# A change to a kernel

A Trainium2 kernel in raw Bass. Each change is traced through the code before it is run; then its result is given, and at the end why.

## The inputs

From the reference program:

~~~python
kernel_name = 'mk_conv_preact_d4_conv_nchw256_r2_007c32'
~~~

The reference program's inputs, by name, type and shape:

~~~text
x: float32 [2, 128, 48, 48]
L0_conv_pw_w: float32 [128, 128]
L0_conv_off_w: float32 [18, 128]
L0_conv_off_b: float32 [18]
L0_conv_dw_w: float32 [128, 3, 3]
L1_conv_w1: float32 [32, 128]
L1_conv_b1: float32 [32]
L1_conv_gamma: float32 [32]
L1_conv_beta: float32 [32]
L1_conv_w2: float32 [6272, 32]
L1_conv_b2: float32 [6272]
L2_conv_w_om: float32 [27, 128, 3, 3]
L2_conv_b_om: float32 [27]
L2_conv_w_dc: float32 [128, 128, 3, 3]
L2_conv_b_dc: float32 [128]
L3_conv_Wq: float32 [128, 128]
L3_conv_Wk: float32 [128, 128]
L3_conv_Wv: float32 [128, 128]
L3_conv_Wo: float32 [128, 128]
~~~

## The kernel

This version passes the check below. Parts that the changes do not touch are left out, as marked.

~~~python
from contextlib import ExitStack
import numpy as np
import concourse.bass as bass
from concourse import mybir
F32 = mybir.dt.float32
BF16 = mybir.dt.bfloat16
I32 = mybir.dt.int32
ALU = mybir.AluOpType
ACT = mybir.ActivationFunctionType
AX = mybir.AxisListType
B, C, H, W = 2, 128, 48, 48
S = H * W
# ... lines 13 to 15 left out
CH = ROWS * W
NCH = S // CH
BANK = 512
K2 = 9
# ... lines 20 to 26 left out
TILES = S // 128
PARTS = 2
SLOTS = 3
TSLOTS = 2
LAG2 = 2
GROUPS = 3
# ... lines 33 to 37 left out
ALL_TILES = B * TILES
# ... lines 39 to 43 left out
NA = 4
RP = NA * RED
RING7 = 5
LAG = 3
HEADS, HD = 8, 16
NH = B * HEADS
KT = S // 128
QC = CH
NQC = S // QC
CHUNKS = NH * NQC
CT = 4
BATCHES = CHUNKS // CT
WPB = KT // 2
# ... lines 57 to 60 left out
LEAD = (CT + 1) * WPC
WARM = LEAD // 9
ROWS_WARM = (29, 47, 65, 83)
# ... lines 64 to 71 stand in the diff
K_PARTS = (0, 1, 2, 0, 1, 0)
# ... lines 73 to 78 stand in the diff
    def link(self, ins):
        self.count += 1
        ins.then_inc(self.sem, 1)
        self.eng.wait_ge(self.sem, self.base + self.count)
# ... lines 83 to 98 stand in the diff
    chain.link(nc.vector.tensor_tensor(t["msq"][:, :], t["mv"][:, :, 0], t["mv"][:, :, 0], ALU.mult))
    nc.vector.tensor_tensor(t["mv"][:, :, 1], t["mv"][:, :, 1], t["msq"][:, :], ALU.add).then_inc(s["stats"], 1)
    dve.wait_ge(s["means"], 1)
    chain.link(nc.vector.tensor_copy(t["gm"][:, :, :].rearrange("p b e -> p (b e)"), t["ps"][:, 0, 0:2 * B]))
    chain.link(nc.vector.tensor_tensor(t["msq"][:, :], t["gm"][:, :, 0], t["gm"][:, :, 0], ALU.mult))
    nc.vector.tensor_tensor(t["var"][:, :], t["gm"][:, :, 1], t["msq"][:, :], ALU.subtract).then_inc(s["var"], 1)
    dve.wait_ge(s["std"], 1)
    chain.link(nc.vector.reciprocal(t["rstd"][:, :], t["std"][:, :]))
    for b in range(B):
        write(b, t["gm"][:, b, 0:1], t["rstd"][:, b:b + 1]).then_inc(s["norm"], 1)
def norm_tensor(nc, pe, s, t):
    pe.wait_ge(s["stats"], 1)
    nc.tensor.matmul(t["ps"][:, 0, 0:2 * B], t["gavg"][:, :], t["mv"][:, :, :].rearrange("p b e -> p (b e)"),
                     start=True, stop=True).then_inc(s["means"], 1)
# ... lines 113 to 118 stand in the diff
SAMPLE_SEMS = GN_SEMS + ("zeroed pw_mm image off_mm offs tok_mm tok ot_mm mask chain index table0 table1 "
                         "gap gaps gather00 gather01 gather02 gather10 gather11 gather12 gather20 gather21 gather22 "
                         "first_corner partial summed turned_mm turned out_mm added diag passed")
def sampling_layer(nc, g, modulated):
    with ExitStack() as ctx:
        def sb(name, shape, dt=F32):
            return ctx.enter_context(nc.sbuf_tensor(f"l{2 * modulated}_{name}", shape, dt))
        s = semaphores(ctx, nc, f"l{2 * modulated}", SAMPLE_SEMS)
        t = g
        ps = g["ps"]
# ... lines 129 to 138 left out
        turned = sb("turned", [128, TSLOTS, K2 * 128])
        if modulated:
# ... lines 141 to 143 left out
            mk = sb("mk", [128, B, TILES * K2])
            wk, offw, offb = g["w_dc"], g["w_om"], g["b_om"]
        else:
            wts = sb("wts", [128, ALL_TILES * K2 * 4])
            idx = sb("idx", [128, ALL_TILES * K2], I32)
            corner = sb("corner", [128, SLOTS, K2, 4 * 128])
            corners = [corner[:, slot, :, :] for slot in range(SLOTS)]
# ... lines 151 to 156 stand in the diff
        from_row = [tb.rearrange("r (c one) -> (r c) one", one=1) for tb in table]
        if modulated:
            g["table2"] = from_row[1]
        tiles = TILES if modulated else ALL_TILES
        gather = [[s[f"gather{slot}{gr}"] for gr in range(GROUPS)] for slot in range(SLOTS)]
        filled = [s["table0"], s["table1"]]
        with nc.Block() as block:
            @block.gpsimd
            def _(pool):
                nc.gpsimd.memset(gap, 0.0).then_inc(s["gap"], 1)
                nc.gpsimd.memset(img[:, :, :], 0.0).then_inc(s["zeroed"], 1)
                def fetch(i, gr):
                    b, slot = i // TILES, i % SLOTS
                    if i >= SLOTS:
                        pool.wait_ge(s["summed"], (i - SLOTS) * GROUPS + gr + 1)
                        pool.sem_inc(s["passed"], 1)
                    for k in range(gr * GK, (gr + 1) * GK):
# ... lines 174 to 181 stand in the diff
                    for gr in range(GROUPS):
                        fetch(i, gr)
            @block.sync
            def _(sp):
                if not modulated:
                    load_first(sp, g)
                sp.wait_ge(s["gap"], 1)
                for b in range(B):
                    sp.dma_start(table[b][0:GUARD, :], gap).then_inc(s["gaps"], 16)
                    sp.dma_start(table[b][QN:TROWS, :], gap).then_inc(s["gaps"], 16)
# ... lines 192 to 194 left out
                for b, part in [(b, part) for b in range(B) for part in range(PARTS)]:
                    sp.wait_ge(s["tok"], b * QT // 4 + -(-(part + 1) * QT // (4 * PARTS)))
# ... lines 197 to 202 left out
                if not modulated:
                    sp.wait_ge(g["rest_loaded"], 16 * (len(CONSTS) - FIRST))
                for b in range(B):
                    sp.wait_ge(filled[b], 16 * len(COPIES) * PARTS)
# ... lines 207 to 216 stand in the diff
                        for r in range(NCH):
                            n = b * NCH + r
# ... lines 219 to 222 left out
                    for q in range(QT // 4):
                        n = b * (QT // 4) + q
# ... lines 225 to 230 stand in the diff
                        nc.scalar.activation(offc[:, b, rd, :], ps[0:OT * RO, 2 + n % 2, 0:CH],
                                             ACT.Identity, bias=offb[:, 0:1]).then_inc(s["offs"], 1)
                    if modulated:
                        act.wait_ge(s["ot_mm"], b + 1)
                        nc.scalar.activation(
                            mk[:, b, :].rearrange("p (a t k) -> p a t k", a=ROUNDS, k=K2),
                            ps[:, 6:8, 0:RT * RO].rearrange("p a (t r) -> p a t r", r=RO)[:, :, :, 2 * K2:3 * K2],
                            ACT.Sigmoid).then_inc(s["mask"], 1)
                act.wait_ge(s["gaps"], 16 * 2 * B)
                act.wait_ge(s["index"], B)
                def first_corner(i):
                    slot = i % SLOTS
                    if i >= SLOTS:
                        act.wait_ge(s["turned_mm"], i - SLOTS + 1)
                    for gr in range(GROUPS):
                        act.wait_ge(gather[slot][gr], 16 * GK * (i // SLOTS + 1))
                        for k in range(gr * GK, (gr + 1) * GK):
                            w = (i * K2 + k) * 4
                            ins = nc.scalar.activation(samp[:, slot, k, :], corners[slot][:, k, 0:128],
# ... lines 250 to 263 left out
            def _(dve):
                if modulated:
                    def write(b, mean, rstd):
                        dve.wait_ge(s["zeroed"], 1)
                        return nc.vector.tensor_scalar(
                            img[:, b, PW + 1:PW + 1 + H * PW].rearrange("p (r w) -> p r w", w=PW)[:, :, 0:W],
                            g["x"][:, b * S:(b + 1) * S].rearrange("p (r w) -> p r w", w=W),
                            mean, rstd, ALU.subtract, ALU.mult)
                else:
# ... lines 273 to 279 stand in the diff
                        last = nc.vector.tensor_scalar(wk[:, k, :], g["ident"][:, :], g["dw"][:, k:k + 1], None,
                                                       ALU.mult)
# ... lines 282 to 312 left out
                def sum_corners(i):
                    slot = i % SLOTS
# ... lines 315 to 325 left out
                def add(i):
                    dve.wait_ge(s["out_mm"], i + 1)
                    xt = g["x"][:, i * 128:(i + 1) * 128]
                    if modulated:
                        ins = nc.vector.scalar_tensor_tensor(xt, ps[:, 6 + i % 2, 0:128], g["b_dc"][:, 0:1], xt,
                                                             ALU.add, ALU.add)
                    else:
                        ins = nc.vector.tensor_tensor(xt, ps[:, 6 + i % 2, 0:128], xt, ALU.add)
                    ins.then_inc(s["added"], 1)
                def stats(i):
# ... lines 336 to 338 left out
                for i in range(tiles + LAG2 + 1):
# ... lines 340 to 343 left out
                    if 0 <= i - LAG2 - 1:
                        stats(i - LAG2 - 1)
            @block.tensor
# ... lines 347 to 353 stand in the diff
                        for r in range(NCH):
                            n = b * NCH + r
# ... lines 356 to 359 left out
                        pe.wait_ge(s["image"], (b + 1) * NCH)
                    for q in range(QT // 4):
# ... lines 362 to 364 left out
                        for j in range(4):
                            at = (4 * q + j) * 128
# ... lines 367 to 372 stand in the diff
                            pe.wait_ge(s["offs"], n - 1)
                        for k in range(taps):
# ... lines 375 to 402 left out
                def combine(i):
                    pe.wait_ge(s["turned"], i + 1)
                    if i >= 2:
                        pe.wait_ge(s["added"], i - 1)
                    for k in range(K2):
                        last = nc.tensor.matmul(ps[:, 6 + i % 2, 0:128], wk[:, k, :],
                                                turned[:, i % TSLOTS, k * 128:(k + 1) * 128],
# ... lines 410 to 419 stand in the diff
    with ExitStack() as ctx:
        def sb(name, shape, dt=F32):
            return ctx.enter_context(nc.sbuf_tensor(f"l1_{name}", shape, dt))
        s = semaphores(ctx, nc, "l1", INV_SEMS)
        ps = g["ps"]
# ... lines 425 to 430 left out
        scale = sb("scale", [RP, 1])
# ... lines 432 to 448 left out
        with nc.Block() as block:
# ... lines 450 to 464 left out
            def _(act):
                norm_scalar(nc, act, s, g)
                for c in range(CHS):
                    act.wait_ge(s["red_mm"], c + 1)
                    nc.scalar.activation(red[:, c * CH:(c + 1) * CH], ps[0:RP, c % 2, 0:CH], ACT.Identity,
                                         bias=g["b1"][:, 0:1]).then_inc(s["red"], 1)
# ... lines 471 to 473 left out
                def relu(c):
                    part = red[:, c * CH:(c + 1) * CH]
# ... lines 476 to 490 left out
            def _(dve):
                def write(b, mean, rstd):
                    return nc.vector.tensor_scalar(inside(b), g["x"][:, b * S:(b + 1) * S]
                                                   .rearrange("p (r w) -> p r w", w=W),
                                                   mean, rstd, ALU.subtract, ALU.mult)
# ... lines 496 to 509 left out
                def multiply(row):
                    ky = row % K7
                    slot = row % RING7
# ... lines 513 to 535 left out
            def _(pe):
# ... lines 537 to 543 left out
                def weights(row, taps, sem):
# ... lines 545 to 547 left out
                    for kx in taps:
                        j, half = kx % NA, kx // NA
# ... lines 550 to 554 left out
                def add(row, sums):
# ... lines 556 to 574 left out
                for row in range(ALL_ROWS + LAG + 1):
# ... lines 576 to 585 left out
                        weights(row, range(NA, K7), "b_mm")
                    if q > 0 and q % K7:
# ... lines 588 to 594 stand in the diff
    def __init__(self):
        self.st, self.ab = {}, {}
# ... lines 597 to 641 left out
def proj_of(w):
    n = 2 * (w - PROJ_AT)
    return range(2 * NCH + n, 2 * NCH + n + 2) if 0 <= n < 2 * NCH else ()
# ... lines 645 to 647 left out
def attention_layer(nc, g, out):
    with ExitStack() as ctx:
        def sb(name, shape, dt=F32):
            return ctx.enter_context(nc.sbuf_tensor(f"l3_{name}", shape, dt))
        s = semaphores(ctx, nc, "l3", ATT_SEMS)
# ... lines 653 to 659 stand in the diff
        ks = sb("ks", [KROWS + MROWS, 2, S], BF16)
        ka = sb("ka", [KROWS, 2, S], BF16)
# ... lines 662 to 666 left out
        identb = sb("identb", [128, 128], BF16)
        o_s = sb("o_s", [128, QC])
# ... lines 669 to 671 left out
        turned = sb("turned", [128, K2 * 128])
# ... lines 673 to 679 left out
        HALF = 2 * NCH
        no = Entries()
        def pieces(gb):
            at = 0
            while at < CT * QC:
                head, q0 = divmod(gb * CT * QC + at, S)
# ... lines 686 to 691 left out
        def last_batch(head):
            return ((head + 1) * NQC - 1) // CT
# ... lines 694 to 696 left out
        def st_bank(n):
            return n % ST_RING
# ... lines 699 to 706 left out
        def part_of(n):
            return 1 - n // NCH % 2, slice(n % NCH * CH, (n % NCH + 1) * CH)
        with nc.Block() as block:
            @block.sync
            def _(sp):
# ... lines 712 to 722 left out
                sp.wait_ge(s["split"], NCH)
                keys(0, ka, kmax)
                sp.wait_ge(s["split"], NCH + CT)
                queries(0)
                keys(0, ks, key)
                sp.wait_ge(s["split"], HALF)
                queries(1)
                keys(1, ka, kmax)
                keys(1, ks, key)
# ... lines 732 to 744 stand in the diff
                            sp.wait_ge(s["st_full"], no.st["score", gb * WPB - 1, 2 * CT - 1] + 1)
                            keys(n, ks, key)
                for c in range(B * NCH):
                    sp.wait_ge(s["ab_free"], no.ab["z", c] + 1)
                    b, r = divmod(c, NCH)
                    sp.dma_start(out[b, :, r * CH:(r + 1) * CH], g["x"][:, c * CH:(c + 1) * CH]).then_inc(s["saved"], 16)
                sp.wait_ge(s["saved"], 16 * B * NCH)
# ... lines 752 to 768 stand in the diff
                        part_c, part_c, weight[:, j, :, c].unsqueeze(2).to_broadcast([128, K2, 128]), ALU.mult))
                def add_corner(j, c, d):
# ... lines 771 to 783 stand in the diff
                    weigh_corner(j, 1)
# ... lines 785 to 793 stand in the diff
                    slot = ga % MAX_SLOTS
                    pool.wait_ge(s["negmax"], ga + 1)
                    if ga >= MAX_SLOTS:
                        pool.wait_ge(s["st_full"], no.st["rows", ga - MAX_SLOTS] + 1)
                    n1, n2, n3 = (nsp[:, slot, :, i] for i in range(3))
                    chain.link(nc.gpsimd.tensor_copy(n1, nm[:, slot, :]))
                    chain.link(nc.gpsimd.tensor_tensor(nr[:, slot, :], nm[:, slot, :], n1, ALU.subtract))
                    chain.link(nc.gpsimd.tensor_copy(n2, nr[:, slot, :]))
# ... lines 802 to 818 stand in the diff
                            fetch(j + 2, q - 2)
                        if q == 3:
# ... lines 821 to 828 left out
                pool.wait_ge(s["st_free"], no.st["value", TILES - 1] + 1)
                take_v(0)
                take_v(1)
                for w in range(WINDOWS):
# ... lines 833 to 845 stand in the diff
                        if n < ALL_MAXIMA and n % WPC == WPC - 1:
                            split_max(n // WPC)
                for c in range(len(Z_AT)):
                    pool.wait_ge(s["ab_free"], no.ab["turn", last_chunk(c) // CT] + 1)
                    if c >= 2:
                        pool.wait_ge(s["st_full"], no.st["z", c - 2] + 1)
                    gather_heads(nc.gpsimd, c).then_inc(s["z_in"], 1)
            @block.scalar
            def _(act):
                def root(b):
                    act.wait_ge(s["var"], b + 1)
                    nc.scalar.activation(g["std"][:, b:b + 1], g["var"][:, b:b + 1], ACT.Sqrt,
                                         bias=g["eps"][:, 0:1]).then_inc(s["std"], 1)
                def scale_corner(j, m):
                    if m >= 2 * K2:
                        return
                    k, c = m // 2, (0, 3)[m % 2]
                    if m % (2 * GK) == 0:
                        act.wait_ge(landed[j % 2][k // GK], 16 * GK * (j // 2 + 1))
                    at = corner[:, j % 2, k, c * 128:(c + 1) * 128]
                    ins = nc.scalar.activation(at, at, ACT.Copy, scale=weight[:, j, k, c:c + 1])
# ... lines 867 to 879 stand in the diff
                    act.wait_ge(s["st_full"], at + 1)
                    nc.scalar.copy(v_all[:, b * HEADS:(b + 1) * HEADS, t, :],
                                   ps[:, st_bank(at), 0:128].rearrange("p (h d) -> p h d", d=HD)) \
                        .then_inc(s["st_free"], 1)
                def exp(w, i):
                    at = no.st["score", w, i]
                    act.wait_ge(s["st_full"], at + 1)
                    if w >= 2:
                        act.wait_ge(s["av_mm"], w - 1)
                    nc.scalar.activation(e[:, w % 2, i, :], ps[:, st_bank(at), 0:QC], ACT.Exp).then_inc(s["st_free"], 1)
                def take_rows(ga):
                    at = no.st["rows", ga]
                    act.wait_ge(s["st_full"], at + 1)
                    nc.scalar.copy(qs[KROWS:KROWS + MROWS, ga // CT % 3, ga % CT * QC:(ga % CT + 1) * QC],
                                   ps[KROWS:KROWS + MROWS, st_bank(at), 0:QC]).then_inc(s["st_free"], 1)
                def take_sums(gb):
                    act.wait_ge(s["av_mm"], (gb + 1) * WPB)
                    if gb:
                        act.wait_ge(s["ab_full"], no.ab["turn", gb - 1] + 1)
                    nc.scalar.copy(o_s[:, :], ps[:, AV, 0:QC]).then_inc(s["o_sb"], 1)
                def take_proj(n):
# ... lines 901 to 907 stand in the diff
                        for head in (HEADS - 2, HEADS - 1):
# ... lines 909 to 915 stand in the diff
                    at = no.st["z", c]
                    act.wait_ge(s["st_full"], at + 1)
                    if c >= 2:
                        act.wait_ge(s["ab_full"], no.ab["z", c - 2] + 1)
# ... lines 920 to 926 stand in the diff
                        take_value(n)
                    if n in ROWS_WARM:
# ... lines 929 to 931 left out
                act.wait_ge(s["const"], 1)
# ... lines 933 to 955 left out
            def _(dve):
                chain = Chain(dve, s["gchain"])
                def statistics(b):
                    chain.link(nc.vector.bn_aggr(g["mv"][:, b, :], g["bst"][:, b, 0:TILES, :].rearrange("p q e -> p (q e)")))
                    chain.link(nc.vector.tensor_tensor(g["msq"][:, b:b + 1], g["mv"][:, b, 0:1], g["mv"][:, b, 0:1], ALU.mult))
                    nc.vector.tensor_tensor(g["mv"][:, b, 1:2], g["mv"][:, b, 1:2], g["msq"][:, b:b + 1], ALU.add) \
                        .then_inc(s["stats"], 1)
                def variance(b, means):
                    means = nc.vector.tensor_copy(g["gm"][:, b, :], means)
                    if b:
                        means.then_inc(s["ab_free"], 1)
                        dve.wait_ge(s["ab_free"], no.ab["means"] + 1)
                    else:
                        chain.link(means)
# ... lines 970 to 994 stand in the diff
                    if u == 0 and ga >= MAX_SLOTS:
                        dve.wait_ge(s["nsplit"], ga - MAX_SLOTS + 1)
                    dve.wait_ge(s["ab_full"], at + 1)
# ... lines 998 to 1014 left out
                def add_z(c):
                    at = no.ab["z", c]
                    dve.wait_ge(s["ab_full"], at + 1)
                    xt = g["x"][:, c * CH:(c + 1) * CH]
                    nc.vector.tensor_tensor(xt, ps[:, ab_bank(at), 0:CH], xt, ALU.add).then_inc(s["ab_free"], 1)
                def take_turned(j, gr):
                    at = no.ab["turned", j, gr]
# ... lines 1022 to 1027 stand in the diff
                    xt = g["x"][:, (TILES + j) * 128:(TILES + j + 1) * 128]
                    nc.vector.scalar_tensor_tensor(xt, ps[:, ab_bank(at), 0:128], g["b_dc"][:, 0:1], xt,
# ... lines 1030 to 1036 stand in the diff
                        take_turned(j, q - 1)
                    if 1 <= j <= TILES:
# ... lines 1039 to 1046 left out
                for w in range(WINDOWS):
                    gb, at = divmod(w, WPB)
                    for j in range(PAIRS):
# ... lines 1050 to 1053 left out
                        if j == BESIDE:
                            beat(WARM + w)
                            if w == NORM_AT:
                                statistics(1)
# ... lines 1058 to 1065 stand in the diff
                dve.wait_ge(s["ab_free"], no.ab["turn", BATCHES - 1] + 1)
                for c in range(len(Z_AT), B * NCH + 2):
                    if c < B * NCH:
                        dve.wait_ge(s["st_full"], no.st["z", c - 2] + 1)
# ... lines 1070 to 1073 left out
            def _(pe):
                def means(b, to):
                    pe.wait_ge(s["stats"], b + 1)
                    return nc.tensor.matmul(to, g["gavg"][:, :], g["mv"][:, b, :], start=True, stop=True)
                means(0, ps[:, 2, 0:2]).then_inc(s["means"], 1)
# ... lines 1079 to 1089 stand in the diff
                    return st_bank(at)
                def enter_ab(at):
# ... lines 1092 to 1106 left out
                def by_query(n):
# ... lines 1108 to 1114 left out
                    q0 = ga % CT * QC + u // NQC * 128
# ... lines 1116 to 1126 left out
                def weigh(w):
# ... lines 1128 to 1140 left out
                    last.then_inc(s["av_mm"], 1)
                def turn_sums(gb):
# ... lines 1143 to 1147 left out
                    last.then_inc(s["ab_full"], 1)
                def value(n):
                    bank = enter_st(no.st["value", n])
                    nc.tensor.matmul(ps[:, bank, 0:128], xg[:, n * 128:(n + 1) * 128], g["wv"][:, :],
# ... lines 1152 to 1158 stand in the diff
                def turn_heads(c):
                    pe.wait_ge(s["z_in"], c + 1)
# ... lines 1161 to 1165 left out
                def project(c):
                    pe.wait_ge(s["st_free"], no.st["z", c] + 1)
# ... lines 1168 to 1180 left out
                def combine(j):
                    pe.wait_ge(s["ab_free"], no.ab["turned", j, GROUPS - 1] + 1)
                    bank = enter_ab(no.ab["combined", j])
                    for k in range(K2):
                        last = nc.tensor.matmul(ps[:, bank, 0:128], g["w_dc"][:, k, :], turned[:, k * 128:(k + 1) * 128],
                                                start=(k == 0), stop=(k == K2 - 1))
                    last.then_inc(s["ab_full"], 1)
# ... lines 1188 to 1193 left out
                for n in range(LEAD):
                    by_query(n)
                    if n < TILES:
                        value(n)
# ... lines 1198 to 1203 stand in the diff
                for w in range(WINDOWS):
                    gb, at = divmod(w, WPB)
# ... lines 1206 to 1236 left out
CONSTS = [
# ... lines 1238 to 1241 left out
    ("w_om", [128, K2, RO]), ("b_om", [OT * RO, 1]), ("w_dc", [128, K2, 128]), ("b_dc", [128, 1]),
    ("wqk", [128, 2, 128]), ("wv", [128, 128]), ("wo", [128, 128]),
# ... lines 1244 to 1251 stand in the diff
    for name, shape in CONSTS[FIRST:]:
        sp.dma_start(g[name][:], g["consts"][name]).then_inc(g["rest_loaded"], 16)
EARLY = ("pw", "off_w", "off_b", "dw", "w1", "b1", "gamma", "beta", "w2", "b2")
def program(nc, x, consts, out):
    with ExitStack() as ctx:
        g = {name: ctx.enter_context(nc.sbuf_tensor(f"c_{name}", shape, F32)) for name, shape in CONSTS
             if name not in EARLY}
        for name, shape in (("bst", [128, B, TILES, 6]), ("mv", [128, B, 2]), ("msq", [128, B]), ("gm", [128, B, 2]),
                            ("var", [128, B]), ("std", [128, B]), ("rstd", [128, B]), ("eps", [128, 1])):
            g[name] = ctx.enter_context(nc.sbuf_tensor(f"n_{name}", shape, F32))
# ... lines 1262 to 1270 stand in the diff
            for name, shape in CONSTS:
                if name in EARLY:
                    g[name] = early.enter_context(nc.sbuf_tensor(f"c_{name}", shape, F32))
            with nc.Block() as block:
                @block.gpsimd
                def _(pool):
                    nc.gpsimd.memset(g["eps"][:, :], 1e-5).then_inc(g["first_loaded"], 1)
# ... lines 1278 to 1327 left out
~~~

## The check

Each version is built for the chip and then run in the instruction-level simulator with its race detector on. The run must end, and the outputs must be finite and agree with the reference within bounds. A version can fail by a data race, a semaphore race, a deadlock, NaN or inf, wrong values, a read of memory that it has not written, or a refusal by the build. The simulator fills memory that was never written with NaN and refuses most reads of bytes that still belong to an earlier tile.

## Change 1, to the kernel above

~~~diff
--- before.py
+++ after.py
@@ -64,8 +64,8 @@
 ROWS_AT = (2, 4, 6, 8)
 TURN_AT = 2
 BURST, BESIDE = 3, 5
-BEATS, FIRST_BEAT = 5, 2
-NORM_AT, PROJ_AT, VALUES_AT, LOAD_AT = 84, 88, 94, 10
+BEATS, FIRST_BEAT = 5, 5
+NORM_AT, PROJ_AT, VALUES_AT, LOAD_AT = 86, 90, 97, 10
 Z_AT = (0, 1, 2, 3, 4, 5, 6, 7)
 ST_RING, AB, AB_RING, AV = 3, 3, 4, 7
 Q_PARTS = (0, 0, 0, 1, 1, 2)
@@ -73,6 +73,7 @@
 KROWS = len(Q_PARTS) * HD
 MROWS = 3
 MAX_SLOTS = 4
+RESTS = 3
 class Chain:
     def __init__(self, eng, sem):
         self.eng, self.sem, self.count, self.base = eng, sem, 0, 0
@@ -83,16 +84,8 @@
 def semaphores(ctx, nc, prefix, names):
     return {n: ctx.enter_context(nc.semaphore(f"{prefix}_{n}")) for n in names.split()}
 GN_SEMS = "stats means var std norm gchain "
-def norm_vector(nc, dve, s, t, write, stats=None, loaded=None):
+def norm_vector(nc, dve, s, t, write, stats):
     chain = Chain(dve, s["gchain"])
-    if stats is None:
-        stats = NCH
-        for b in range(B):
-            if loaded:
-                dve.wait_ge(loaded[b], 16)
-            for q in range(NCH):
-                last = nc.vector.bn_stats(t["bst"][:, b, q, :], t["x"][:, b * S + q * CH:b * S + (q + 1) * CH])
-        chain.link(last)
     for b in range(B):
         last = nc.vector.bn_aggr(t["mv"][:, b, :], t["bst"][:, b, 0:stats, :].rearrange("p q e -> p (q e)"))
     chain.link(last)
@@ -113,6 +106,30 @@
 def norm_scalar(nc, act, s, t):
     act.wait_ge(s["var"], 1)
     nc.scalar.activation(t["std"][:, :], t["var"][:, :], ACT.Sqrt, bias=t["eps"][:, 0:1]).then_inc(s["std"], 1)
+def norm_vector_of(nc, dve, chain, s, t, b, write, loaded):
+    for q in range(NCH):
+        if q in loaded:
+            dve.wait_ge(loaded[q], 16)
+        last = nc.vector.bn_stats(t["bst"][:, b, q, :], t["x"][:, b * S + q * CH:b * S + (q + 1) * CH])
+    chain.link(last)
+    chain.link(nc.vector.bn_aggr(t["mv"][:, b, :], t["bst"][:, b, 0:NCH, :].rearrange("p q e -> p (q e)")))
+    chain.link(nc.vector.tensor_tensor(t["msq"][:, b:b + 1], t["mv"][:, b, 0:1], t["mv"][:, b, 0:1], ALU.mult))
+    nc.vector.tensor_tensor(t["mv"][:, b, 1:2], t["mv"][:, b, 1:2], t["msq"][:, b:b + 1], ALU.add).then_inc(s["stats"], 1)
+    dve.wait_ge(s["means"], b + 1)
+    chain.link(nc.vector.tensor_copy(t["gm"][:, b, :], t["ps"][:, 0, 2 * b:2 * b + 2]))
+    chain.link(nc.vector.tensor_tensor(t["msq"][:, b:b + 1], t["gm"][:, b, 0:1], t["gm"][:, b, 0:1], ALU.mult))
+    nc.vector.tensor_tensor(t["var"][:, b:b + 1], t["gm"][:, b, 1:2], t["msq"][:, b:b + 1], ALU.subtract).then_inc(s["var"], 1)
+    dve.wait_ge(s["std"], b + 1)
+    chain.link(nc.vector.reciprocal(t["rstd"][:, b:b + 1], t["std"][:, b:b + 1]))
+    write(b, t["gm"][:, b, 0:1], t["rstd"][:, b:b + 1]).then_inc(s["norm"], 1)
+def norm_tensor_of(nc, pe, s, t, b):
+    pe.wait_ge(s["stats"], b + 1)
+    nc.tensor.matmul(t["ps"][:, 0, 2 * b:2 * b + 2], t["gavg"][:, :], t["mv"][:, b, :], start=True, stop=True) \
+        .then_inc(s["means"], 1)
+def norm_scalar_of(nc, act, s, t, b):
+    act.wait_ge(s["var"], b + 1)
+    nc.scalar.activation(t["std"][:, b:b + 1], t["var"][:, b:b + 1], ACT.Sqrt, bias=t["eps"][:, 0:1]) \
+        .then_inc(s["std"], 1)
 def window(img, b, r, ky, kx):
     at = (ROWS * r + ky) * PW + kx
     return img[:, b, at:at + ROWS * PW].rearrange("p (r w) -> p r w", w=PW)[:, :, 0:W]
@@ -151,6 +168,7 @@
             wk = sb("wk", [128, K2, 128])
             offw, offb = g["off_w"], g["off_b"]
             xg = sb("xg", [128, N])
+            early = sb("early", [128, 1])
         gap = turned[0:GUARD, 0, 0:TWIDE]
         taps = K2 if modulated else 1
         table = [nc.dram_tensor(f"table{2 * modulated}_{b}", [TROWS, TWIDE], F32).ap() for b in range(B)]
@@ -174,8 +192,8 @@
                         nc.gpsimd.indirect_dma_start(
                             corners[slot][:, k, :], None, from_row[b],
                             bass.IndirectOffsetOnAxis(ap=idx[:, i * K2 + k:i * K2 + k + 1], axis=0),
-                        ).then_inc((gather if i < tiles else g["landed2"])[slot][gr], 16)
-                for i in range(TILES + 2 if modulated else ALL_TILES):
+                        ).then_inc(gather[slot][gr], 16)
+                for i in range(tiles):
                     if i % TILES == 0:
                         pool.wait_ge(filled[i // TILES], 16 * len(COPIES) * PARTS)
                         pool.wait_ge(s["index"], i // TILES + 1)
@@ -207,10 +225,9 @@
             @block.scalar
             def _(act):
                 if not modulated:
+                    nc.scalar.activation(early[:, :], g["eps"][:, 0:1], ACT.Sqrt)
                     act.wait_ge(g["first_loaded"], g["first_total"])
-                norm_scalar(nc, act, s, t)
-                if modulated:
-                    nc.scalar.activation(mk[:, 0, 0:1], g["eps"][:, 0:1], ACT.Sigmoid)
+                norm_scalar_of(nc, act, s, t, 0)
                 act.wait_ge(s["zeroed"], 1)
                 for b in range(B):
                     if not modulated:
@@ -225,6 +242,10 @@
                         act.wait_ge(s["tok_mm"], n + 1)
                         nc.scalar.copy(tok[:, b, 4 * q:4 * q + 4, :].rearrange("p t c -> p (t c)"),
                                        ps[:, 4 + n % 2, :]).then_inc(s["tok"], 1)
+                    if b == 0:
+                        norm_scalar_of(nc, act, s, t, 1)
+                        if modulated:
+                            nc.scalar.activation(mk[:, 0, 0:1], g["eps"][:, 0:1], ACT.Sigmoid)
                     for rd in range(ROUNDS):
                         n = b * ROUNDS + rd
                         act.wait_ge(s["off_mm"], n + 1)
@@ -273,7 +294,9 @@
                     def write(b, mean, rstd):
                         return nc.vector.tensor_scalar(xg[:, b * S:(b + 1) * S], g["x"][:, b * S:(b + 1) * S],
                                                        mean, rstd, ALU.subtract, ALU.mult)
-                norm_vector(nc, dve, s, t, write, loaded=None if modulated else g["x_loaded"])
+                gn = Chain(dve, s["gchain"])
+                for b in range(B):
+                    norm_vector_of(nc, dve, gn, s, t, b, write, {} if modulated else g["x_loaded"][b])
                 if not modulated:
                     dve.wait_ge(g["first_loaded"], g["first_total"])
                     for k in range(K2):
@@ -347,7 +370,7 @@
             def _(pe):
                 if not modulated:
                     pe.wait_ge(g["first_loaded"], g["first_total"])
-                norm_tensor(nc, pe, s, t)
+                norm_tensor_of(nc, pe, s, t, 0)
                 for b in range(B):
                     pe.wait_ge(s["norm"], b + 1)
                     if not modulated:
@@ -367,6 +390,8 @@
                             last = nc.tensor.transpose(ps[:, 4 + n % 2, j * 128:(j + 1) * 128],
                                                        img[:, b, at:at + 128], g["ident"][:, :])
                         last.then_inc(s["tok_mm"], 1)
+                    if b == 0:
+                        norm_tensor_of(nc, pe, s, t, 1)
                     for rd in range(ROUNDS):
                         n = b * ROUNDS + rd
                         if n >= 2:
@@ -410,10 +435,10 @@
                                                 start=(k == 0), stop=(k == K2 - 1))
                     last.then_inc(s["out_mm"], 1)
                 for i in range(tiles + 1):
+                    if i >= 1:
+                        combine(i - 1)
                     if i < tiles:
                         turn(i)
-                    if i >= 1:
-                        combine(i - 1)
 INV_SEMS = GN_SEMS + ("zeroed padded red_mm red rvar rstd rnorm chain relu a_mm b_mm products psum "
                       "row_mm out_t back_mm added")
 def involution_layer(nc, g):
@@ -588,7 +613,7 @@
                         add(q, range(1, NA))
                     if q > 0 and q % K7 == 0:
                         turn_back(q // K7 - 1)
-ATT_SEMS = GN_SEMS + ("const proj part1 part2 split kmax0 kmax1 key0 key1 query0 query1 query2 "
+ATT_SEMS = GN_SEMS + ("const ones proj part1 part2 part3 less split kmax0 kmax1 key0 key1 query0 query1 query2 "
                       "v_slot st_full st_free ab_full ab_free av_mm negmax nsplit o_sb ochain z_in "
                       "saved pchain scaled mixed")
 class Entries:
@@ -653,7 +678,7 @@
         ps = g["ps"]
         xg = sb("xg", [128, N])
         part = sb("part", [128, 2, 3, S], BF16)
-        rest = sb("rest", [128, 2, CH])
+        rest = sb("rest", [128, RESTS, CH])
         v_all = sb("v_all", [128, NH, KT, HD])
         v_s = sb("v_s", [128, 2, KT, 32])
         qs = sb("qs", [KROWS + MROWS, 3, CT * QC], BF16)
@@ -732,13 +757,17 @@
                 queries(2)
                 for gb in range(BATCHES):
                     if gb == LOAD_AT:
-                        sp.wait_ge(s["split"], 2 * HALF)
+                        sp.wait_ge(s["split"], HALF + NCH)
                     for n in range(2, NH):
                         if (NQC * (n - 1) * WPC - LEAD) // (PAIRS * WPB) == gb - 1:
                             sp.wait_ge(s["ab_full"], no.ab["max", NQC * (n - 1) * WPC - 1] + 1)
                             keys(n, ka, kmax)
                     if gb and gb + 2 < BATCHES:
                         sp.wait_ge(s["st_full"], no.st["score", gb * WPB - 1, 2 * CT - 1] + 1)
+                        if gb == LOAD_AT:
+                            sp.wait_ge(s["split"], HALF + NCH + CT)
+                        if gb == LOAD_AT + 1:
+                            sp.wait_ge(s["split"], 2 * HALF)
                         queries(gb + 2)
                     for n in range(2, NH):
                         if last_batch(n - 2) == gb - 1:
@@ -752,17 +781,6 @@
             @block.gpsimd
             def _(pool):
                 chain = Chain(pool, s["pchain"])
-                for n in range(HALF):
-                    side, cols = part_of(n)
-                    pool.wait_ge(s["part2"], 2 * n + 2)
-                    nc.gpsimd.tensor_tensor(part[:, side, 2, cols], rest[:, n % 2, :], part[:, side, 1, cols],
-                                            ALU.subtract).then_inc(s["split"], 1)
-                chain.link(nc.gpsimd.memset(v_s[:, :, :, HD:32], 0.0))
-                chain.link(nc.gpsimd.memset(ks[KROWS:KROWS + MROWS, :, :], 1.0))
-                chain.link(nc.gpsimd.memset(o_s[:, :], 1.0))
-                chain.link(nc.gpsimd.tensor_copy(identb[:, :], g["ident"][:, :]))
-                nc.gpsimd.memset(v_s[:, :, :, HD:HD + 1], 1.0).then_inc(s["const"], 1)
-                pool.wait_ge(s["const"], 1)
                 def weigh_corner(j, c):
                     part_c = corner[:, j % 2, :, c * 128:(c + 1) * 128]
                     chain.link(nc.gpsimd.tensor_tensor(
@@ -771,13 +789,27 @@
                     to, by = (corner[:, j % 2, :, i * 128:(i + 1) * 128] for i in (c, d))
                     return nc.gpsimd.tensor_tensor(to, to, by, ALU.add)
                 def fetch(j, gr):
-                    pool.wait_ge(s["ab_full"], no.ab["turned", j - 2, gr] + 1)
+                    if j >= 2:
+                        pool.wait_ge(s["ab_full"], no.ab["turned", j - 2, gr] + 1)
                     for k in range(gr * GK, (gr + 1) * GK):
                         at = (TILES + j) * K2 + k
                         nc.gpsimd.indirect_dma_start(
                             corner[:, j % 2, k, :], None, g["table2"],
                             bass.IndirectOffsetOnAxis(ap=g["idx2"][:, at:at + 1], axis=0),
                         ).then_inc(landed[j % 2][gr], 16)
+                for gr in range(GROUPS - 1):
+                    fetch(0, gr)
+                for n in range(HALF):
+                    side, cols = part_of(n)
+                    pool.wait_ge(s["part3"], n + 1)
+                    nc.gpsimd.tensor_tensor(part[:, side, 2, cols], rest[:, n % RESTS, :], part[:, side, 1, cols],
+                                            ALU.subtract).then_inc(s["split"], 1)
+                fetch(0, GROUPS - 1)
+                chain.link(nc.gpsimd.memset(v_s[:, :, :, HD:32], 0.0))
+                chain.link(nc.gpsimd.memset(o_s[:, :], 1.0))
+                chain.link(nc.gpsimd.tensor_copy(identb[:, :], g["ident"][:, :]))
+                nc.gpsimd.memset(v_s[:, :, :, HD:HD + 1], 1.0).then_inc(s["const"], 1)
+                pool.wait_ge(s["const"], 1)
                 def weigh_second(j):
                     for gr in range(GROUPS):
                         pool.wait_ge(landed[j % 2][gr], 16 * GK * (j // 2 + 1))
@@ -785,9 +817,6 @@
                 def add_first(j):
                     pool.wait_ge(s["scaled"], j + 1)
                     add_corner(j, 0, 3).then_inc(s["mixed"], 1)
-                weigh_second(0)
-                weigh_corner(0, 2)
-                chain.link(add_corner(0, 1, 2))
                 def take_v(n):
                     nc.gpsimd.tensor_copy(v_s[:, n % 2, :, 0:HD], v_all[:, n, :, :]).then_inc(s["v_slot"], 1)
                 def split_max(ga):
@@ -802,17 +831,16 @@
                     nc.gpsimd.tensor_tensor(n3, nr[:, slot, :], n2, ALU.subtract).then_inc(s["nsplit"], 1)
                 def split_parts(n):
                     side, cols = part_of(n)
-                    pool.wait_ge(s["st_free"], no.st["proj", n] + 1)
-                    y = rest[:, n % 2, :]
-                    p0, p1, p2 = (part[:, side, i, cols] for i in range(3))
-                    chain.link(nc.gpsimd.tensor_tensor(y, y, p0, ALU.subtract))
+                    pool.wait_ge(s["less"], n - HALF + 1)
+                    y = rest[:, n % RESTS, :]
+                    p1, p2 = (part[:, side, i, cols] for i in range(1, 3))
                     chain.link(nc.gpsimd.tensor_copy(p1, y))
                     nc.gpsimd.tensor_tensor(p2, y, p1, ALU.subtract).then_inc(s["split"], 1)
                 def beat(at):
                     j, q = turned_at(at)
                     if q == 0 and 0 <= j < TILES:
                         add_first(j)
-                    if 0 < j + 1 < TILES:
+                    if 0 <= j + 1 < TILES:
                         if q == 1:
                             weigh_second(j + 1)
                         if 2 <= q and j + 2 < TILES:
@@ -833,13 +861,15 @@
                     gb, at = divmod(w, WPB)
                     if at == 0 and gb:
                         for n in range(2, NH):
-                            if last_batch(n - 2) == gb - 1:
-                                if n == HEADS:
-                                    pool.wait_ge(s["st_free"], no.st["value", B * TILES - 1] + 1)
+                            if n != HEADS and last_batch(n - 2) == gb - 1:
                                 pool.wait_ge(s["av_mm"], gb * WPB)
                                 take_v(n)
+                    if w == VALUES_AT + TILES // 2:
+                        pool.wait_ge(s["st_free"], no.st["value", B * TILES - 1] + 1)
+                        pool.wait_ge(s["av_mm"], (last_batch(HEADS - 2) + 1) * WPB)
+                        take_v(HEADS)
                     beat(WARM + w)
-                    for n in proj_of(w):
+                    for n in proj_of(w - 1):
                         split_parts(n)
                     for j in range(PAIRS):
                         n = max_of(w, j)
@@ -867,13 +897,16 @@
                     if m == 2 * K2 - 1:
                         ins.then_inc(s["scaled"], 1)
                 root(0)
-                for m in range(2 * K2):
-                    scale_corner(0, m)
-                for n in range(HALF):
-                    side, cols = part_of(n)
-                    act.wait_ge(s["proj"], n + 1)
-                    nc.scalar.activation(part[:, side, 0, cols], ps[:, n % 2, 0:CH],
-                                         ACT.Copy, scale=HD ** -0.5 if side == 0 else 1.0).then_inc(s["part1"], 1)
+                for n in range(HALF + 1):
+                    if n < HALF:
+                        side, cols = part_of(n)
+                        act.wait_ge(s["proj"], n + 1)
+                        nc.scalar.activation(part[:, side, 0, cols], ps[:, n % 3, 0:CH],
+                                             ACT.Copy, scale=HD ** -0.5 if side == 0 else 1.0).then_inc(s["part1"], 1)
+                    if n:
+                        side, cols = part_of(n - 1)
+                        act.wait_ge(s["part2"], n)
+                        nc.scalar.copy(part[:, side, 1, cols], rest[:, (n - 1) % RESTS, :]).then_inc(s["part3"], 1)
                 def take_value(n):
                     b, t = divmod(n, TILES)
                     at = no.st["value", n]
@@ -901,7 +934,7 @@
                     side, cols = part_of(n)
                     at = no.st["proj", n]
                     act.wait_ge(s["st_full"], at + 1)
-                    act.wait_ge(s["split"], n - 1)
+                    act.wait_ge(s["split"], n - RESTS + 1)
                     if n == HALF:
                         for gb in range(BATCHES // 2 - 3, BATCHES // 2):
                             act.wait_ge(query[gb % 3], query_total(gb))
@@ -909,7 +942,7 @@
                             act.wait_ge(kmax[head % 2], (head // 2 + 1) * KEY_LOADS)
                             act.wait_ge(key[head % 2], (head // 2 + 1) * KEY_LOADS)
                     by = HD ** -0.5 if side == 0 else 1.0
-                    nc.scalar.activation(rest[:, n % 2, :], ps[:, st_bank(at), 0:CH], ACT.Copy, scale=by)
+                    nc.scalar.activation(rest[:, n % RESTS, :], ps[:, st_bank(at), 0:CH], ACT.Copy, scale=by)
                     nc.scalar.activation(part[:, side, 0, cols], ps[:, st_bank(at), 0:CH], ACT.Copy, scale=by) \
                         .then_inc(s["st_free"], 1)
                 def take_z(c):
@@ -920,7 +953,7 @@
                     nc.scalar.copy(z_t[:, c % 2, :], ps[:, st_bank(at), 0:CH]).then_inc(s["st_free"], 1)
                 def beat(at, i):
                     j, q = turned_at(at)
-                    if 0 < j + 1 < TILES:
+                    if 0 <= j + 1 < TILES:
                         scale_corner(j + 1, 4 * q + i)
                 for n in range(LEAD):
                     if n < TILES:
@@ -970,25 +1003,27 @@
                     chain.link(nc.vector.tensor_tensor(g["msq"][:, b:b + 1], g["gm"][:, b, 0:1], g["gm"][:, b, 0:1], ALU.mult))
                     nc.vector.tensor_tensor(g["var"][:, b:b + 1], g["gm"][:, b, 1:2], g["msq"][:, b:b + 1], ALU.subtract) \
                         .then_inc(s["var"], 1)
-                def normalised(b):
+                def invert(b):
                     dve.wait_ge(s["std"], b + 1)
                     chain.link(nc.vector.reciprocal(g["rstd"][:, b:b + 1], g["std"][:, b:b + 1]))
-                    nc.vector.tensor_scalar(xg[:, b * S:(b + 1) * S], g["x"][:, b * S:(b + 1) * S], g["gm"][:, b, 0:1],
+                def normalised(b, q0, q1):
+                    cols = slice(b * S + q0 * CH, b * S + q1 * CH)
+                    nc.vector.tensor_scalar(xg[:, cols], g["x"][:, cols], g["gm"][:, b, 0:1],
                                             g["rstd"][:, b:b + 1], ALU.subtract, ALU.mult).then_inc(s["norm"], 1)
                 statistics(0)
                 dve.wait_ge(s["means"], 1)
                 variance(0, ps[:, 2, 0:2])
-                normalised(0)
+                invert(0)
+                normalised(0, 0, NCH)
+                nc.vector.memset(ks[KROWS:KROWS + MROWS, :, :], 1.0).then_inc(s["ones"], 1)
                 for n in range(HALF):
                     side, cols = part_of(n)
                     dve.wait_ge(s["part1"], n + 1)
-                    if n >= 2:
-                        dve.wait_ge(s["split"], n - 1)
-                    nc.vector.scalar_tensor_tensor(rest[:, n % 2, :], ps[:, n % 2, 0:CH],
+                    if n >= RESTS:
+                        dve.wait_ge(s["split"], n - RESTS + 1)
+                    nc.vector.scalar_tensor_tensor(rest[:, n % RESTS, :], ps[:, n % 3, 0:CH],
                                                    HD ** -0.5 if side == 0 else 1.0, part[:, side, 0, cols],
                                                    ALU.mult, ALU.subtract).then_inc(s["part2"], 1)
-                    dve.wait_ge(s["part2"], 2 * n + 1)
-                    nc.vector.tensor_copy(part[:, side, 1, cols], rest[:, n % 2, :]).then_inc(s["part2"], 1)
                 def reduce(n):
                     ga, u = divmod(n, WPC)
                     at = no.ab["max", n]
@@ -1022,6 +1057,11 @@
                     dve.wait_ge(s["ab_full"], at + 1)
                     nc.vector.tensor_copy(turned[:, gr * CH:(gr + 1) * CH], ps[:, ab_bank(at), 0:CH]) \
                         .then_inc(s["ab_free"], 1)
+                def less_first(n):
+                    side, cols = part_of(n)
+                    dve.wait_ge(s["st_free"], no.st["proj", n] + 1)
+                    y = rest[:, n % RESTS, :]
+                    nc.vector.tensor_tensor(y, y, part[:, side, 0, cols], ALU.subtract).then_inc(s["less"], 1)
                 def add_sample(j):
                     at = no.ab["combined", j]
                     dve.wait_ge(s["ab_full"], at + 1)
@@ -1030,7 +1070,9 @@
                                                    ALU.add, ALU.add).then_inc(s["ab_free"], 1)
                 def sample_stats(j):
                     dve.wait_ge(s["ab_free"], no.ab["combined", j] + 1)
-                    nc.vector.bn_stats(g["bst"][:, 1, j, :], g["x"][:, (TILES + j) * 128:(TILES + j + 1) * 128])
+                    ins = nc.vector.bn_stats(g["bst"][:, 1, j, :], g["x"][:, (TILES + j) * 128:(TILES + j + 1) * 128])
+                    if j == TILES - 1:
+                        chain.link(ins)
                 def beat(at):
                     j, q = turned_at(at)
                     if 0 <= j < TILES and 1 <= q <= GROUPS:
@@ -1058,8 +1100,12 @@
                             if w == NORM_AT + 1:
                                 dve.wait_ge(s["ab_full"], no.ab["means"] + 1)
                                 variance(1, ps[:, ab_bank(no.ab["means"]), 0:2])
-                            if w == NORM_AT + 3:
-                                normalised(1)
+                        if w == NORM_AT + 3 and j < NCH:
+                            if j == 0:
+                                invert(1)
+                            normalised(1, j, j + 1)
+                        if j in (1, 3) and j // 2 < len(proj_of(w - 1)):
+                            less_first(proj_of(w - 1)[j // 2])
                     if gb == BATCHES - 1 and at in Z_AT:
                         add_z(Z_AT.index(at))
                 normalise(BATCHES - 1)
@@ -1079,11 +1125,11 @@
                 pe.wait_ge(s["norm"], 1)
                 for n in range(HALF):
                     side, r = 1 - n // NCH, n % NCH
-                    if n >= 2:
-                        pe.wait_ge(s["part2"], 2 * n - 3)
-                    nc.tensor.matmul(ps[:, n % 2, 0:CH], g["wqk"][:, side, :], xg[:, r * CH:(r + 1) * CH],
+                    if n >= 3:
+                        pe.wait_ge(s["part2"], n - 2)
+                    nc.tensor.matmul(ps[:, n % 3, 0:CH], g["wqk"][:, side, :], xg[:, r * CH:(r + 1) * CH],
                                      start=True, stop=True).then_inc(s["proj"], 1)
-                pe.wait_ge(s["part2"], 2 * HALF)
+                pe.wait_ge(s["part2"], HALF)
                 def enter_st(at):
                     if at >= ST_RING:
                         pe.wait_ge(s["st_free"], at - ST_RING + 1)
@@ -1152,7 +1198,7 @@
                                      start=True, stop=True).then_inc(s["st_full"], 1)
                 def proj(n):
                     side, r = 1 - n // NCH % 2, n % NCH
-                    pe.wait_ge(s["norm"], 2)
+                    pe.wait_ge(s["norm"], 1 + NCH)
                     bank = enter_st(no.st["proj", n])
                     nc.tensor.matmul(ps[:, bank, 0:CH], g["wqk"][:, side, :], xg[:, S + r * CH:S + (r + 1) * CH],
                                      start=True, stop=True).then_inc(s["st_full"], 1)
@@ -1198,6 +1244,7 @@
                     if n in ROWS_WARM:
                         if n == ROWS_WARM[0]:
                             pe.wait_ge(s["const"], 1)
+                            pe.wait_ge(s["ones"], 1)
                         rows(ROWS_WARM.index(n))
                     if n % 9 == 8:
                         beat(n // 9)
@@ -1244,8 +1291,11 @@
 ]
 FIRST = 7
 def load_first(sp, g):
-    for b in range(B):
-        sp.dma_start(g["x"][:, b * S:(b + 1) * S], g["in_x"][b, :, :]).then_inc(g["x_loaded"][b], 16)
+    half = NCH // 2
+    for b, q in ((0, 0), (0, half)):
+        sp.dma_start(g["x"][:, q * CH:(q + half) * CH], g["in_x"][b, :, q * CH:(q + half) * CH]) \
+            .then_inc(g["x_loaded"][b][q], 16)
+    sp.dma_start(g["x"][:, S:2 * S], g["in_x"][1, :, :]).then_inc(g["x_loaded"][1][0], 16)
     for name, shape in CONSTS[:FIRST]:
         sp.dma_start(g[name][:], g["consts"][name]).then_inc(g["first_loaded"], 16)
 def load_rest(sp, g):
@@ -1262,9 +1312,9 @@
         g["in_x"], g["consts"] = x, consts
         g["x"] = ctx.enter_context(nc.sbuf_tensor("x_map", [128, N], F32))
         g["ps"] = ctx.enter_context(nc.psum_tensor("ps", [128, 8, BANK], F32))
-        g.update(semaphores(ctx, nc, "g", "first_loaded rest_loaded x0_loaded x1_loaded "
+        g.update(semaphores(ctx, nc, "g", "first_loaded rest_loaded x0_loaded x1_loaded x2_loaded "
                             "landed00 landed01 landed02 landed10 landed11 landed12"))
-        g["x_loaded"] = [g["x0_loaded"], g["x1_loaded"]]
+        g["x_loaded"] = [{0: g["x0_loaded"], NCH // 2: g["x1_loaded"]}, {0: g["x2_loaded"]}]
         g["landed2"] = [[g[f"landed{slot}{gr}"] for gr in range(GROUPS)] for slot in range(2)]
         g["first_total"] = 16 * FIRST + 1
         with ExitStack() as early:
~~~

### Trace

1. The hunks in order.
 - Constants: FIRST_BEAT 2→5, NORM_AT 84→86, PROJ_AT 88→90, VALUES_AT 94→97, RESTS=3.
 - `norm_vector` loses its own bn_stats; per-sample `norm_*_of` arrive (bst, mv, msq, gm, var, std, rstd, ps bank 0 columns 2b:2b+2).
 - Sampling layer: `early` [128,1]; fetches for `i >= tiles` dropped; ACT, DVE and PE use per-sample norms; PE runs `combine(i-1)` before `turn(i)`.
 - Attention: sems `ones`, `part3`, `less`; `rest` 3 slots; new split waits on SP; pool fetches sample tile 0 itself; ACT takes part 1; DVE takes the ones memset and `less_first`; `normalised` in six pieces; projection banks n%3; `norm` target 1+NCH.
 - Loads: x in three DMAs with three sems.

2. Sizes. S=2304, and bn_stats and projection on CH fit CH=384, NCH=6, HALF=12, TILES=18. WPC=18, LEAD=90, WARM=10, WPB=9, BATCHES=24, WINDOWS=216, PAIRS=8.

3. Loads. `half`=3: columns 0:1152 and 1152:2304 for sample 0, then S:2S. `loaded` keys are 0 and 3, then 0. bn_stats q=0..2 follow x0_loaded, q=3..5 x1_loaded, sample 1 x2_loaded. Each semaphore has one DMA and one target of 16. Covered.

4. Is `g["eps"]` written before the early Sqrt, which now precedes the first_loaded wait? The memset stands in an earlier `nc.Block()`, and the sampling layer opens its own Block. The kernel passes constants across such boundaries with only SP waiting on rest_loaded, so the boundary orders engines. `early` is never read. The lines between the blocks are left out; the printed structure orders the read.

5. Per-sample norm, sample 1. PE issues its means matmul after the sample 0 transposes, into bank 0. For layer 0, image≥6 has been met, so ACT has emptied the pw banks; DVE read columns 0:2 before norm 1, which PE awaited. DVE waits means≥2 and PE waits norm≥2 before sample 1. ACT waits var≥2 after its sample 0 token copies. Could this cycle? Before stats 2 PE needs first_loaded (layer 0), stats 1, norm 1, image and tok; DVE reaches stats 2 with no PE dependency except means 1. No cycle. Each dependent pair on DVE has a `chain.link` with one running count, so gchain targets do not restart.

6. combine/turn swap. `combine(i-1)` waits turned≥i, fed from turn(i-1), and added≥i-2, fed from out_mm of tile i-3. first_corner(i) waits turned_mm≥i-2. None of the printed waits requires turn(i). The evacuation loop is left out in part; nothing printed closes a cycle.

7. Fetches. Old i=18,19 went to slots 0 and 1 and to landed2. Now j=0 groups 0,1 go first and group 2 after the splits. Beats with j=-1, q=2..4 fetch j=1, groups 0..2; j=0 fetches j=2 with its turned wait. Thus landed[0] and landed[1] each reach 16*GK once before the first use. With FIRST_BEAT 5, at=0..4 are j=-1, and ACT's m=4q+i covers 0..17. Pool's weigh_second(0) comes at q=1, and add_first(0) at j=0 waits scaled≥1. idx2 and table2 were completed in the preceding layer, whose pool waited index and filled for sample 0 and whose SP waits filled for both samples.

8. First projections. n=0..2 enter banks 0,1,2; n=3 waits part2≥1, so bank 0 was read by DVE, and by ACT before it through part1. Means in bank 2 were consumed before norm 1, which PE awaited. rest slots: DVE n=3 waits split≥1, which implies part3≥1, so both readers are done. ACT n: part1, then waits part2≥n for chunk n-1. DVE for n-1 needs split≥n-3, whose part3 ACT gave earlier. The last trip n=12 handles chunk 11. No hang, and split transitively covers all three parts for SP.

9. `ones`: DVE writes ks partitions 96..98, while key DMAs fill 0..95. PE waits ones≥1 at the first rows, before any score. Partition start 96 is the fourth quadrant.

10. NORM_AT against the last sample tile. The last sample beat j=18 begins at at=95, w=85. Statistics at w=86 follow beat(96), q=1; previously q=2. Does sample_stats(17) precede it? Its q is on a left-out line. The added `chain.link(ins)` for j=TILES-1 fits q≤1 with bn_aggr immediately after, and supplies the needed wait, since the Trainium skill (VectorE page) says same-engine order does not make a read-after-write safe. Nothing printed puts it later.

11. Normalise at w=89: invert, then pieces j=0..5; norm reaches 1+6=7, and proj at w=90 waits 7. The pieces cover columns S..2S exactly.

12. Second projections, n=12..23 in w=90..95. take_proj(n) waits split≥n-2: slot n%3 last belonged to n-3, released. less_first(n) waits its st_free and pool waits less≥n-11; both count from chunk 12. DVE handles proj_of(w-1) at j=1,3; for w=96 that is 22,23. ACT for n+1 in window w needs DVE's j=1 of the same window; a hang would need PE to be held before maxima 0 and 1 by the three-slot st ring. The proj placement is left out, so this stays a small doubt.

13. SP. At gb=10, split≥18 gives all K of sample 1 for keys(8, ka). queries(12) covers chunks 0..3 of head 8, n=18..21, split≥22. queries(13) at gb=11 waits 24. The maxima of chunk 48 start near w=96, and split 22 arrives at pool w=95. ACT's wait at n=HALF concerns queries 9..11 and heads 6,7, issued by gb=9. No loop with the new waits.

14. take_v(8) at w=106: value(35) is issued by w=105, and head 6 ends in batch 10, av_mm≥99. v_slot order is 7 (w=81), 8 (w=106), 9 (w=108). Rows of batch 12 have their nsplit by then: maxima reach 937 after w=105, past 935 for chunk 51.

15. Space: `rest` grows 1536 bytes per partition; the total cannot be formed from the printed lines.

16. Forecast: no fault follows from the printed code. The riskiest new access is the three-slot `rest` handed ACT→DVE→pool, closed by `act.wait_ge(s["split"], n - RESTS + 1)` and `pool.wait_ge(s["less"], n - HALF + 1)`. The remaining doubts are the unseen beat lines and the st ring in step 12. A pass is expected.

Verdict before the run: it passes the check (chance of passing: 73 in 100).

### Result

The version passed the check. It also gave the right result on a Trainium2 chip.

## Why change 1 passed

A near version failed with a data race:

~~~text
RaceCondition: Single-core race (core 0)
READ(n_bst) without proper synchronization with prior op WRITE(n_bst) which is DVE instruction #3274, but this READ is only synchronized with DVE instructions through #3269.
Prior Instruction I-20133 : DVE BNStats wait:S[l3_ab_free]>=857 out=[dt.float32@n_bst_set+210:[[216, 128], [1, 6]]] in=[dt.float32@x_map_set+4480:[[4608, 128], [1, 128]]] 
Current Instruction I-20134 : DVE BNStatsAggregate out=[dt.float32@n_mv_set+2:[[4, 128], [1, 2]]] in=[dt.float32@n_bst_set+108:[[216, 128], [1, 108]]]  update:S[l3_gchain]++1
~~~

From that version to this one:

~~~diff
--- before.py
+++ after.py
@@ -862,9 +862,11 @@
                     if at == 0 and gb:
                         for n in range(2, NH):
-                            if last_batch(n - 2) == gb - 1:
-                                if n == HEADS:
-                                    pool.wait_ge(s["st_free"], no.st["value", B * TILES - 1] + 1)
+                            if n != HEADS and last_batch(n - 2) == gb - 1:
                                 pool.wait_ge(s["av_mm"], gb * WPB)
                                 take_v(n)
+                    if w == VALUES_AT + TILES // 2:
+                        pool.wait_ge(s["st_free"], no.st["value", B * TILES - 1] + 1)
+                        pool.wait_ge(s["av_mm"], (last_batch(HEADS - 2) + 1) * WPB)
+                        take_v(HEADS)
                     beat(WARM + w)
                     for n in proj_of(w - 1):
@@ -1069,5 +1071,7 @@
                 def sample_stats(j):
                     dve.wait_ge(s["ab_free"], no.ab["combined", j] + 1)
-                    nc.vector.bn_stats(g["bst"][:, 1, j, :], g["x"][:, (TILES + j) * 128:(TILES + j + 1) * 128])
+                    ins = nc.vector.bn_stats(g["bst"][:, 1, j, :], g["x"][:, (TILES + j) * 128:(TILES + j + 1) * 128])
+                    if j == TILES - 1:
+                        chain.link(ins)
                 def beat(at):
                     j, q = turned_at(at)
~~~

The riskiest place is the hand-over of `bst` for the second sample on the vector engine. With `FIRST_BEAT` 5 and `NORM_AT` 86, `beat(WARM + w)` at w = 86 passes 96, which is 91 past the first beat: j = 18, q = 1. That beat runs `sample_stats(17)`, and `statistics(1)` comes straight after it. The old constants, 2 and 84, gave q = 2.

The near version's message shows this pair with neighbouring ids. I-20133 is the BNStats writing `n_bst` at 210 = 108 + 17·6, from `x_map` at 4480 = 35·128. I-20134 is the aggregate reading 108 elements from 108. The reader was synchronised only through #3269, and the writer is #3274. The writer's `l3_ab_free` wait orders it after the add that feeds it and says nothing of its own completion.

This version keeps the instruction as `ins` and adds `if j == TILES - 1: chain.link(ins)`. The link increments `gchain` and makes the queue wait for it, so the last statistics, and those issued before them in the vector engine's strict FIFO, have landed before `bn_aggr` reads.

The rule comes from the message and from the Trainium skill's VectorE page: program order on that engine does not make a read after a write safe.

The trace in hindsight. Step 10 decided the case. It put the last sample's beat and `statistics(1)` at w = 86 with q = 1, against q = 2 before, and named the added link as the needed wait. The near version's neighbouring ids confirm what its left-out beat line hid. 

Steps 4, 6 and 12 leaned on left-out lines: the close of the earlier block, the evacuation loop, and the place of `proj` in the window. Step 2 took ROWS (for CH), WPC, WINDOWS and PAIRS from lines not printed. The pass settles the doubt about a hang in step 12 and the space total left open in step 15, and the message's offsets agree with TILES = 18.

To carry over. When a change moves the window of an aggregate relative to the beats that produce its inputs, recompute which producer now comes directly before it on the vector engine, and look for a wait on that producer's own completion rather than on its input.
